# A change to a kernel

A Trainium2 kernel in raw Bass for eight cores. Each change is traced through the code before it is run; then its result is given, and at the end why.

## The inputs

From the reference program:

~~~python
kernel_name = 'mk_seq_postln_d1_jaxref_1024_7c282a'
def setup_inputs(seed: int = 0):
    np.random.seed(seed)
    _w = jnp.asarray
    def _L0_attn_setup():
        import jax, jax.numpy as jnp
        import numpy as np
        DIM = 1024
        NUM_HEADS = 16
        NUM_KV_HEADS = 2
        HEAD_DIM = DIM // NUM_HEADS
        REPEATS = NUM_HEADS // NUM_KV_HEADS
        WINDOW = 256
        HALF = WINDOW // 2
        BATCH, SEQ = (2, 2048)
        key = jax.random.key(seed)
        ks = jax.random.split(key, 9)
        sc = 1.0 / np.sqrt(DIM)
        return {'x': jax.random.normal(ks[0], (BATCH, SEQ, DIM), jnp.float32), 'Wq': jax.random.normal(ks[1], (DIM, NUM_HEADS * HEAD_DIM), jnp.float32) * sc, 'bq': jax.random.normal(ks[2], (NUM_HEADS * HEAD_DIM,), jnp.float32) * 0.01, 'Wk': jax.random.normal(ks[3], (DIM, NUM_KV_HEADS * HEAD_DIM), jnp.float32) * sc, 'bk': jax.random.normal(ks[4], (NUM_KV_HEADS * HEAD_DIM,), jnp.float32) * 0.01, 'Wv': jax.random.normal(ks[5], (DIM, NUM_KV_HEADS * HEAD_DIM), jnp.float32) * sc, 'bv': jax.random.normal(ks[6], (NUM_KV_HEADS * HEAD_DIM,), jnp.float32) * 0.01, 'Wo': jax.random.normal(ks[7], (DIM, DIM), jnp.float32) * sc, 'bo': jax.random.normal(ks[8], (DIM,), jnp.float32) * 0.01}
    _L0_attn_in = _L0_attn_setup()
    def _L0_ffn_setup():
        import jax, jax.numpy as jnp
        import numpy as np
        OUT_FEATURES = 512
        IN_FEATURES = 512
        def _unfold_tt(G1, G2):
            W = jnp.einsum('abcd,cefg->abefdg', G1, G2)
            return W.reshape(OUT_FEATURES, IN_FEATURES)
        key = jax.random.key(seed)
        ks = jax.random.split(key, 5)
        std = np.sqrt(2.0 / IN_FEATURES).astype(np.float32)
        x = jax.random.normal(ks[0], (8, 4096, 2 * IN_FEATURES), dtype=jnp.float32)
        G1_R = jax.random.uniform(ks[1], (1, 32, 4, 32), jnp.float32, -std, std)
        G2_R = jax.random.uniform(ks[2], (4, 16, 1, 16), jnp.float32, -std, std)
        G1_I = jax.random.uniform(ks[3], (1, 32, 4, 32), jnp.float32, -std, std)
        G2_I = jax.random.uniform(ks[4], (4, 16, 1, 16), jnp.float32, -std, std)
        bias_real = jnp.zeros((OUT_FEATURES,), jnp.float32)
        bias_imag = jnp.zeros((OUT_FEATURES,), jnp.float32)
        return {'x': x, 'G1_R': G1_R, 'G2_R': G2_R, 'G1_I': G1_I, 'G2_I': G2_I, 'bias_real': bias_real, 'bias_imag': bias_imag}
    _L0_ffn_in = _L0_ffn_setup()
    _d = {
        "L0_attn_x": _L0_attn_in["x"],
        "L0_attn_Wq": _L0_attn_in["Wq"],
        "L0_attn_bq": _L0_attn_in["bq"],
        "L0_attn_Wk": _L0_attn_in["Wk"],
        "L0_attn_bk": _L0_attn_in["bk"],
        "L0_attn_Wv": _L0_attn_in["Wv"],
        "L0_attn_bv": _L0_attn_in["bv"],
        "L0_attn_Wo": _L0_attn_in["Wo"],
        "L0_attn_bo": _L0_attn_in["bo"],
        "L0_ffn_G1_R": _L0_ffn_in["G1_R"],
        "L0_ffn_G2_R": _L0_ffn_in["G2_R"],
        "L0_ffn_G1_I": _L0_ffn_in["G1_I"],
        "L0_ffn_G2_I": _L0_ffn_in["G2_I"],
        "L0_ffn_bias_real": _L0_ffn_in["bias_real"],
        "L0_ffn_bias_imag": _L0_ffn_in["bias_imag"],
    }
    _x0 = _d["L0_attn_x"]
    _d["L0_attn_x"] = jax.random.normal(jax.random.fold_in(jax.random.key(seed), 1), (16, 2048, 1024), dtype=_x0.dtype)
    del _x0
    return _d
~~~

## The kernel

This version passes the check below. Parts that the changes do not touch are left out, as marked.

~~~python
import numpy as np
import ml_dtypes
import concourse.bass as bass
import concourse.mybir as mybir
from concourse.ap import AP
from concourse.bass_utils import run_bass_kernel_spmd
F32 = mybir.dt.float32
BF16 = mybir.dt.bfloat16
AF = mybir.ActivationFunctionType
ALU = mybir.AluOpType
D = 1024
NT = 32
SEQT = 16
NG = 8
Q_END = NT - 4
K3 = Q_END - 4
XW = 1536
EPS = 1e-5
SHIFT = -32.0
KTW = 18 * 128
VBW = 18 * 130
BLOCKS = [0, 2, 1]
EXPOS = {0: 0, 2: 2048, 1: 4096}
# ... lines 24 to 33 left out
def build_nc():
    nc = bass.Bass("TRN2", target_bir_lowering=False)
    def dram_in(name, shape, dt=F32):
        return nc.dram_tensor(name, shape, dt, kind="ExternalInput").ap()
    x_d = dram_in("x", [NT * 128, D])
    xt_d = dram_in("xt", [NT * 128, D])
    wq_d = dram_in("wq", [128, 8 * D])
    bq_d = dram_in("bq", [128, 8])
    wk_d = dram_in("wk", [128, D])
    bk_d = dram_in("bk", [128, 1])
    wv_d = dram_in("wv", [128, D])
    bv_d = dram_in("bv", [128])
    wo_d = dram_in("wo", [128, 8 * D])
    bo_d = dram_in("bo", [D])
    g_d = dram_in("g", [128, 576])
    beta_d = dram_in("beta", [D])
    mask_d = dram_in("mask", [128, 256], BF16)
    dmask_d = dram_in("dmask", [128, 512], BF16)
    ident_d = dram_in("ident", [128, 128], BF16)
    y_d = nc.dram_tensor("y", [NT * 128, D], F32, kind="ExternalOutput").ap()
    def sb(name, cols, dt):
        return nc.alloc_sbuf_tensor(name, [128, cols], dt).ap()
    wq_sb = sb("wq_sb", 8192, BF16)
    wo_sb = sb("wo_sb", 8192, BF16)
    wk_sb = sb("wk_sb", 1024, BF16)
    wv_sb = sb("wv_sb", 1024, BF16)
# ... lines 60 to 62 left out
    wd = sb("wd", 2048, BF16)
    wsn = sb("wsn", 2048, BF16)
    XT = sb("XT", 2 * 4096, BF16)
    QT = sb("QT", 2 * 4096, BF16)
    KT = sb("KT", 2 * KTW, BF16)
    VB = sb("VB", 2 * VBW, BF16)
    EX = sb("EX", 2 * 6144, BF16)
    attn = sb("attn", 2 * D, BF16)
    attnT = sb("attnT", 2 * D, BF16)
    xr = sb("xr", 4 * D, F32)
    x1 = sb("x1", 2 * D, BF16)
    x1T = sb("x1T", 2 * XW, BF16)
    xb = sb("xb", 4 * D, F32)
# ... lines 76 to 86 left out
    nm2 = sb("nm2", 4, F32)
    nb1 = sb("nb1", 4, F32)
    nb2 = sb("nb2", 4, F32)
    bq_sb = sb("bq_sb", 8, F32)
    bk_sb = sb("bk_sb", 1, F32)
    bv_b = sb("bv_b", 128, F32)
    bo_b = sb("bo_b", D, F32)
    beta_b = sb("beta_b", D, F32)
    shift = sb("shift", 1, F32)
    eps = sb("eps", 1, F32)
    mask = sb("mask_s", 256, BF16)
    dmask = sb("dmask_s", 512, BF16)
    ident = sb("ident_s", 128, BF16)
    gb = sb("gb", 576, BF16)
    gexp = xb.bitcast(BF16)
    pS = nc.alloc_psum_tensor("pS", [128, 2048], F32).ap()
    pW = nc.alloc_psum_tensor("pW", [128, 2048], F32).ap()
    def ap(base, offset, dims):
        return AP(base.tensor, offset, dims)
    def sem(name):
        return nc.alloc_semaphore(name)
    d_dmask = sem("d_dmask")
    d_const = sem("d_const")
    d_ident = sem("d_ident")
    d_mask = sem("d_mask")
    d_bo = sem("d_bo")
    d_beta = sem("d_beta")
    d_gates = sem("d_gates")
    d_wk = sem("d_wk")
    d_x0 = [sem(f"d_x0_{i}") for i in range(2)]
    act_h = sem("act_h")
    d_wv = sem("d_wv")
    d_wq = [sem(f"d_wq{i}") for i in range(8)]
    d_wo = [sem("d_wo0"), sem("d_wo1")]
    d_xr = [sem(f"d_xr{i}") for i in range(4)]
    d_y = [sem(f"d_y{i}") for i in range(4)]
    d_xt = [sem(f"d_xt{i}") for i in range(8)]
    d_at = [sem(f"d_at{i}") for i in range(2)]
    d_x1t = [sem(f"d_x1t{i}") for i in range(2)]
    pe_w = sem("pe_w")
    pe_s = sem("pe_s")
    pe_a = sem("pe_a")
    act_w = sem("act_w")
# ... lines 130 to 138 left out
    dve_w = sem("dve_w")
# ... lines 140 to 148 left out
    gp_i = sem("gp_i")
    gp_r = sem("gp_r")
    gp_b = sem("gp_b")
    gp_x1 = sem("gp_x1")
    head = [("K", 0), ("V", 0), ("Q", 0), ("Q", 1), ("Q", 2)] + [("G", n) for n in range(4, 8)] + [("Q", n) for n in range(3, 8)]
    wlist = [(u, (n % 4,)) for n, u in enumerate(head)]
    for i in range(NT):
        g, j = i // 4, i % 4
        p, o, r = i - 1, i - 2, i - 4
        S = [(("S", 3 * i + k), (4, 5, 6, 7)) for k in range(3)]
        A = [(("A", 2 * p + k), (2, 3)) for k in range(2)] if p >= 0 else []
        Q = [(("Q", n), (b,)) for n, b in q_chunks(i)]
        V = [(("V", (g + 1) * 4 + j), (2,))]
        K = [(("K", g + 1), (3,))] if j == 0 else []
        if r < 0:
            O = [(("O", 2 * o + k), (k,)) for k in range(2)] if o >= 0 else []
            if i == 0:
                G = [(("G", n), ((n + 2) % 4,)) for n in range(4)]
                wlist += G[:2] + S[:1] + Q[:1] + S[1:2] + Q[1:] + V + S[2:] + K + G[2:]
            elif i == 1:
                wlist += S[:1] + A[:1] + Q[:1] + S[1:2] + A[1:] + Q[1:2] + S[2:] + Q[2:] + V
            elif i == 2:
# ... lines 171 to 173 left out
        elif i < Q_END:
            F = [(("F", 2 * r), (2,)), (("F", 2 * r + 1), (3,)), (("H", r), (1,))]
            O = [(("O", 2 * o + k), (k,)) for k in range(2)]
            wlist += S[:1] + A[:1] + Q[:1] + A[1:] + Q[1:] + S[1:2] + F + S[2:] + O[:1] + V + K + O[1:]
        else:
            F = [(("F", 2 * r + k), (k,)) for k in range(2)]
            O = [(("O", 2 * o + k), (k,)) for k in range(2)]
# ... lines 181 to 187 left out
    wpos, wbank, wempty, wfree = {}, {}, {}, {}
# ... lines 189 to 195 left out
        wbank[u] = banks[0]
# ... lines 197 to 202 left out
    def emptied(u):
        return wempty[u]
# ... lines 205 to 210 left out
    ACT_OUT = list(range(N1))
# ... lines 212 to 217 left out
    def out_done(t):
        if t in ACT_OUT:
            return act_o, ACT_OUT.index(t) + 1
        return dve_o, t + 1 - sum(a < t for a in ACT_OUT)
    def stat_count(k, t):
        return order.index((k, t)) + 1
    def vready(t):
        return emptied(("V", 0 if t < 4 else t))
    def bank(u):
        b = wbank[u]
        return (pW if b < 4 else pS)[:, b % 4 * 512:(b % 4 + 1) * 512]
    def strided(u, offset, dims):
        b = wbank[u]
        return ap(pW if b < 4 else pS, b % 4 * 512 + offset, [[2048, 128]] + dims)
    with nc.Block() as blk:
        @blk.sync
        def _(sp):
            sp.dma_start(xb[:, 0:D], wk_d).then_inc(d_wk, 16)
            for t in range(2):
                sp.dma_start(xb[:, (t + 1) * D:(t + 2) * D],
                             xt_d[t * 128:(t + 1) * 128, :]).then_inc(d_x0[t], 16)
            sp.dma_start(bk_sb, bk_d).then_inc(d_const, 16)
            sp.dma_start(bv_b, ap(bv_d, 0, [[0, 128], [1, 128]])).then_inc(d_const, 16)
            sp.dma_start(dmask, dmask_d).then_inc(d_dmask, 16)
            sp.dma_start(bq_sb, bq_d).then_inc(d_const, 16)
            sp.wait_ge(d_xt[3], 16)
            sp.dma_start(mask, mask_d).then_inc(d_mask, 16)
            sp.dma_start(ident, ident_d).then_inc(d_ident, 16)
            def load_r(t):
                sp.dma_start(xr[:, t % 4 * D:(t % 4 + 1) * D],
                             x_d[t * 128:(t + 1) * 128, :]).then_inc(d_xr[t % 4], 16)
            def attn_t(p):
                sp.wait_ge(dve_n, 2 * p + 2)
                if p >= 2:
                    sp.wait_ge(pe_w, wpos[("O", 2 * (p - 2) + 1)] + 1)
# ... lines 253 to 260 left out
            def store(r):
                sp.wait_ge(*out_done(r))
                sp.dma_start(y_d[r * 128:(r + 1) * 128, :],
                             xb[:, r % 4 * D:(r % 4 + 1) * D]).then_inc(d_y[r % 4], 16)
            sp.wait_ge(d_wo[0], 2 * 16)
            sp.dma_start(bo_b, ap(bo_d, 0, [[0, 128], [1, D]])).then_inc(d_bo, 16)
            load_r(0)
            load_r(1)
            for s in range(1, NT):
# ... lines 270 to 295 left out
        def _(gp):
            def load_x(t):
                gp.dma_start(XT[:, t % 8 * 1024:(t % 8 + 1) * 1024],
                             xt_d[t * 128:(t + 1) * 128, :]).then_inc(d_xt[t % 8], 16)
            gp.dma_start(wv_sb, wv_d).then_inc(d_wv, 16)
            load_x(2)
            load_x(3)
            for t in range(8):
                gp.dma_start(wq_sb[:, t * 1024:(t + 1) * 1024],
                             wq_d[:, t * 1024:(t + 1) * 1024]).then_inc(d_wq[t], 16)
                if t == 0:
                    gp.dma_start(gb, g_d).then_inc(d_gates, 16)
            for t in range(4, 8):
                load_x(t)
            for h in range(2):
                for q in range(2):
                    o = h * 4096 + q * 2048
                    gp.dma_start(wo_sb[:, o:o + 2048], wo_d[:, o:o + 2048]).then_inc(d_wo[h], 16)
            gp.memset(KT[:, 0:128], 0.0)
            gp.memset(KT[:, 17 * 128:19 * 128], 0.0)
            gp.memset(KT[:, 35 * 128:36 * 128], 0.0).then_inc(gp_i, 1)
            for i in range(NT + 3):
                t = i + 8
                if t < NT:
                    gp.wait_ge(pe_w, wpos[("V", t - 8 if t >= 12 else 0)] + 1)
                    gp.wait_ge(pe_w, wpos[("Q", (t // 4 - 2) * 8 + 7)] + 1)
                    load_x(t)
                r1, o = i - 3, i - 1
                if 0 <= r1 < NT:
                    if i == 3:
                        gp.wait_ge(d_beta, 16)
                        gp.wait_ge(pe_w, wpos[("G", 3)] + 1)
                    if r1 in GP_X1:
                        gp.wait_ge(act_r1, r1 + 1)
                        gp.wait_ge(d_x1t[r1 % 2], r1 // 2 * 16)
                        gp.tensor_scalar(x1[:, r1 % 2 * D:(r1 % 2 + 1) * D], xr[:, r1 % 4 * D:(r1 % 4 + 1) * D],
                                         mv1[:, r1 % 4 * 2:r1 % 4 * 2 + 1], rs1[:, r1 % 4:r1 % 4 + 1],
                                         ALU.subtract, ALU.mult).then_inc(gp_x1, 1)
                    gp.wait_ge(*x1_done(r1))
                    if i < NT:
                        gp.wait_ge(dve_m, 2 * i + 1)
                    if r1 >= 4:
                        gp.wait_ge(d_y[r1 % 4], r1 // 4 * 16)
                    gp.tensor_tensor(xb[:, r1 % 4 * D:(r1 % 4 + 1) * D], x1[:, r1 % 2 * D:(r1 % 2 + 1) * D],
                                     beta_b, ALU.add).then_inc(gp_b, 1)
                if 0 <= o < NT:
                    if i == 1:
                        gp.wait_ge(d_bo, 16)
                    gp.wait_ge(d_xr[o % 4], (o // 4 + 1) * 16)
                    if i < NT:
                        gp.wait_ge(dve_m, 2 * i + 2)
                    gp.tensor_tensor(xr[:, o % 4 * D:(o % 4 + 1) * D], xr[:, o % 4 * D:(o % 4 + 1) * D],
                                     bo_b, ALU.add).then_inc(gp_r, 1)
        @blk.tensor
        def _(pe):
            def take_w(u):
                for done, n in sorted(wfree[u], key=lambda f: f[1]):
                    pe.wait_ge(done, n)
                return bank(u)
            def gates(n):
                m, dc = n // 4, n % 4
                if dc == 0:
                    pe.wait_ge(d_gates, 16)
                    pe.wait_ge(dve_g, 2 - m)
                p = take_w(("G", n))
                product = gexp if m == 0 else EX
                for e in range(16):
                    i = pe.matmul(p[:, e * 32:(e + 1) * 32],
                                  product[:, e * 512 + dc * 128:e * 512 + (dc + 1) * 128],
                                  gb[:, m * 32:(m + 1) * 32], start=True, stop=True)
                i.then_inc(pe_w, 1)
            def rhs_x(g, c):
                return ap(XT, g % 2 * 4096 + c * 128, [[8192, 128], [1024, 4], [1, 128]])
            def k_proj(g):
                p = take_w(("K", g))
                for c in range(8):
                    i = pe.matmul(p, wk_sb[:, c * 128:(c + 1) * 128], rhs_x(g, c), start=c == 0, stop=c == 7)
                i.then_inc(pe_w, 1)
            def v_tile(p, col, t):
                for c in range(8):
                    i = pe.matmul(p[:, col:col + 128],
                                  XT[:, t // 4 % 2 * 4096 + t % 4 * 1024 + c * 128:
                                     t // 4 % 2 * 4096 + t % 4 * 1024 + (c + 1) * 128],
                                  wv_sb[:, c * 128:(c + 1) * 128], start=c == 0, stop=c == 7)
                return i
            def q_proj(n):
                g, t = n // 8, n % 8
                p = take_w(("Q", n))
                for c in range(8):
                    i = pe.matmul(p, wq_sb[:, t * 1024 + c * 128:t * 1024 + (c + 1) * 128], rhs_x(g, c),
                                  start=c == 0, stop=c == 7)
                i.then_inc(pe_w, 1)
            def scores(s, k):
                c = BLOCKS[k]
                take_w(("S", 3 * s + k))
                b, sl = s // SEQT, s % SEQT
                for pair in range(2):
                    for gq in range(2):
                        i = pe.matmul(pS[:, pair * 1024 + gq * 512:pair * 1024 + (gq + 1) * 512],
                                      KT[64 * gq:64 * gq + 64,
                                         b * KTW + (sl + c) * 128:b * KTW + (sl + c + 1) * 128],
                                      ap(QT, 64 * gq * 8192 + s // 4 % 2 * 4096 + pair * 2048 + s % 4 * 128,
                                         [[8192, 64], [512, 4], [1, 128]]),
                                      start=True, stop=True, tile_position=(64 * gq, 0))
                i.then_inc(pe_s, 1)
            def av(p, pair):
                b, sl = p // SEQT, p % SEQT
                if pair == 0:
                    pe.wait_ge(dve_m, 2 * p + 2)
                    pe.wait_ge(act_e, 3 * p + 3)
                    pe.wait_ge(*vready(min(p + 1, b * SEQT + SEQT - 1)))
                u = ("A", 2 * p + pair)
                take_w(u)
                for gq in range(2):
                    for c in range(3):
                        for hh in range(4):
                            e0 = p % 2 * 6144 + EXPOS[c] + pair * 1024 + gq * 512 + hh * 128
                            v0 = b * VBW + (sl + c) * 130 + gq * 65
                            i = pe.matmul(strided(u, gq * 512 + hh * 65, [[1, 65]]),
                                          EX[:, e0:e0 + 128], VB[:, v0:v0 + 65],
                                          start=c == 0 and hh == 0, stop=c == 2 and hh == 3)
                i.then_inc(pe_a, 1)
            def ffn(r, half):
                if half == 0:
                    if r < N1:
                        pe.wait_ge(d_x1t[r % 2], (r // 2 + 1) * 16)
                    else:
                        pe.wait_ge(*emptied(("T", 1)))
                p = take_w(("F", 2 * r + half))
                for c in range(8):
                    if half == 0:
                        w = wrt if c < 4 else witn
                    else:
                        w = wit if c < 4 else wrt
                    i = pe.matmul(p, x1T[:, r % 2 * XW + c * 128:r % 2 * XW + (c + 1) * 128],
                                  w[:, c % 4 * 512:(c % 4 + 1) * 512], start=c == 0, stop=c == 7)
                i.then_inc(pe_w, 1)
# ... lines 433 to 453 left out
            def wo(p, half):
                if half == 0:
                    if p < N1:
                        pe.wait_ge(d_at[p % 2], (p // 2 + 1) * 16)
                    else:
                        pe.wait_ge(*emptied(("T", 0)))
                if p == 0:
                    pe.wait_ge(d_wo[half], 2 * 16)
                ps = take_w(("O", 2 * p + half))
                for c in range(8):
                    i = pe.matmul(ps, attnT[:, p % 2 * D + c * 128:p % 2 * D + (c + 1) * 128],
                                  wo_sb[:, half * 4096 + c * 512:half * 4096 + (c + 1) * 512],
                                  start=c == 0, stop=c == 7)
                i.then_inc(pe_w, 1)
            pk = take_w(("K", 0))
            pv = take_w(("V", 0))
            for t in range(4):
                if t < 2:
                    pe.wait_ge(act_h, t + 2)
                else:
                    pe.wait_ge(d_xt[t], 16)
                for c in range(8):
                    i = pe.matmul(pk[:, t * 128:(t + 1) * 128], wk_sb[:, c * 128:(c + 1) * 128],
                                  XT[:, t * 1024 + c * 128:t * 1024 + (c + 1) * 128], start=c == 0, stop=c == 7)
                if t == 0:
                    pe.wait_ge(d_wv, 16)
                if t == 3:
                    i.then_inc(pe_w, 1)
                i = v_tile(pv, t * 128, t)
            i.then_inc(pe_w, 1)
            for n in range(8):
                if n == 3:
                    for m in range(4, 8):
                        gates(m)
                pe.wait_ge(d_wq[n], 16)
                q_proj(n)
            gates(0)
            gates(1)
            pe.wait_ge(dve_i, 1)
            pe.wait_ge(gp_i, 1)
            for s in range(NT):
                p, o, r = s - 1, s - 2, s - 4
# ... lines 496 to 498 left out
                if s == 0 or j == 3 and s + 1 < NT:
                    pe.wait_ge(*emptied(("K", (s + 1) // 4)))
                if j == 0 and s < Q_END:
                    new_x = [(d_xt[t % 8], (t // 8 + (1 if t % 8 >= 2 else 0)) * 16) for t in range(4 * g + 4, 4 * g + 8)]
                else:
                    new_x = []
                scores(s, 0)
                if p >= 0:
                    av(p, 0)
                if s < Q_END:
                    for landed, n in new_x:
                        pe.wait_ge(landed, n)
                    t = (g + 1) * 4 + j
                    q = [n for n, b in q_chunks(s)]
                    q_proj(q[0])
                    if s == 0:
                        scores(0, 1)
                        q_proj(q[1])
                        v_tile(take_w(("V", t)), 0, t).then_inc(pe_w, 1)
                        scores(0, 2)
                        k_proj(1)
                        gates(2)
                        gates(3)
                    elif r < 0:
                        scores(s, 1)
                        av(p, 1)
# ... lines 525 to 531 left out
                        v_tile(take_w(("V", t)), 0, t).then_inc(pe_w, 1)
# ... lines 533 to 543 left out
                        v_tile(take_w(("V", t)), 0, t).then_inc(pe_w, 1)
# ... lines 545 to 555 left out
            def transposes(n, src, slot):
                p = take_w(("T", n)).bitcast(BF16)
                for c in range(8):
                    i = pe.transpose(p[:, c * 128:(c + 1) * 128],
                                     src[:, slot * D + c * 128:slot * D + (c + 1) * 128], ident)
                i.then_inc(pe_w, 1)
            av(N1, 0)
            av(N1, 1)
            ffn(N4, 0)
            ffn(N4, 1)
            pe.wait_ge(d_ident, 16)
            pe.wait_ge(*emptied(("A", 2 * N1 + 1)))
            transposes(0, attn, N1 % 2)
            wo(N2, 0)
# ... lines 570 to 582 left out
        def _(act):
            def q_out(n):
                g, t = n // 8, n % 8
                act.wait_ge(pe_w, wpos[("Q", n)] + 1)
                if t == 0 and g >= 2:
                    act.wait_ge(pe_s, 3 * 4 * (g - 1))
                act.activation(QT[:, g % 2 * 4096 + t * 512:g % 2 * 4096 + (t + 1) * 512], bank(("Q", n)),
                               AF.Identity, bias=bq_sb[:, t:t + 1]).then_inc(act_w, 1)
            def k_out(g):
                act.wait_ge(pe_w, wpos[("K", g)] + 1)
                k0 = g // 4 * KTW + (g % 4 * 4 + 1) * 128
                act.activation(KT[:, k0:k0 + 512], bank(("K", g)), AF.Identity, bias=bk_sb).then_inc(act_w, 1)
# ... lines 595 to 606 left out
            def copy_t(n, dst, slot):
                u = ("T", n)
                act.wait_ge(pe_w, wpos[u] + 1)
                act.activation(dst[:, slot:slot + D], bank(u).bitcast(BF16), AF.Copy).then_inc(act_w, 1)
# ... lines 611 to 625 left out
            def out_norm(r):
                minus_mean(r, mv2, rs2, act_r2, nm2, nb2)
                act.activation(xb[:, r % 4 * D:(r % 4 + 1) * D], xb[:, r % 4 * D:(r % 4 + 1) * D], AF.Identity,
                               bias=nb2[:, r % 4:r % 4 + 1], scale=rs2[:, r % 4:r % 4 + 1]).then_inc(act_o, 1)
            act.wait_ge(dve_i, 1)
            act.activation(nm1[:, 0:1], eps, AF.Copy)
            act.wait_ge(d_wk, 16)
            act.activation(wk_sb, xb[:, 0:D], AF.Copy).then_inc(act_h, 1)
            for t in range(2):
                act.wait_ge(d_x0[t], 16)
                act.activation(XT[:, t * D:(t + 1) * D], xb[:, (t + 1) * D:(t + 2) * D], AF.Copy).then_inc(act_h, 1)
            act.wait_ge(d_const, 3 * 16)
            k_out(0)
            for n in range(8):
                q_out(n)
            n_ln = 0
            for s in range(NT):
# ... lines 643 to 692 left out
        def _(v):
            def gate_products(m):
                if m == 0:
                    out = ap(gexp, 0, [[8192, 128], [512, 16], [16, 32], [1, 16]])
                else:
                    out = ap(EX, 0, [[2 * 6144, 128], [512, 16], [16, 32], [1, 16]])
                v.tensor_tensor(out, ap(gb, 64 + m * 256, [[576, 128], [16, 16], [0, 32], [1, 16]]),
                                ap(dmask, 0, [[512, 128], [0, 16], [16, 32], [1, 16]]),
                                ALU.mult).then_inc(dve_g, 1)
            def gate_out(n):
                m, dc = n // 4, n % 4
                v.wait_ge(pe_w, wpos[("G", n)] + 1)
                v.tensor_copy(ap(wrt if m == 0 else wit, dc * 512, [[2048, 128], [16, 32], [1, 16]]),
                              ap(pW, wbank[("G", n)] * 512, [[2048, 128], [1, 32], [32, 16]])).then_inc(dve_w, 1)
            def v_out(t, n):
                u = ("V", t)
                v.wait_ge(pe_w, wpos[u] + 1)
                v0 = t // SEQT * VBW + (t % SEQT + 1) * 130
                v.tensor_tensor(ap(VB, v0, [[2 * VBW, 128], [130, n], [65, 2], [1, 64]]),
                                ap(pW, wbank[u] * 512, [[2048, 128], [128, n], [64, 2], [1, 64]]),
                                ap(bv_b, 0, [[128, 128], [0, n], [64, 2], [1, 64]]),
                                ALU.add).then_inc(dve_w, 1)
            def masked(s, k):
                v.wait_ge(act_e, 3 * s + k + 1)
                e = ap(EX, s % 2 * 6144 + 2048 * k, [[2 * 6144, 128], [128, 16], [1, 128]])
                v.tensor_tensor(e, e, ap(mask, k * 128, [[256, 128], [0, 16], [1, 128]]),
                                ALU.mult).then_inc(dve_m, 1)
            def norm(p, pair):
                n = 2 * p + pair + 1
                u = ("A", 2 * p + pair)
                v.wait_ge(pe_a, n)
                rec = Rrec[:, pair * 8:(pair + 1) * 8]
                v.reciprocal(ap(Rrec, pair * 8, [[16, 128], [4, 2], [1, 4]]),
                             strided(u, 64, [[512, 2], [65, 4]])).then_inc(dve_rc, 1)
                v.wait_ge(dve_rc, n)
                if pair == 0 and p >= 2:
                    v.wait_ge(d_at[p % 2], p // 2 * 16)
                v.tensor_tensor(ap(attn, p % 2 * D + pair * 256, [[2 * D, 128], [512, 2], [64, 4], [1, 64]]),
                                strided(u, 0, [[512, 2], [65, 4], [1, 64]]),
                                ap(Rrec, pair * 8, [[16, 128], [4, 2], [1, 4], [0, 64]]),
                                ALU.mult).then_inc(dve_n, 1)
            def residual(u, buf, slot, half, ready, n):
                if half == 0:
                    v.wait_ge(ready, n)
                v.wait_ge(pe_w, wpos[u] + 1)
                b0 = slot * D + half * 512
                v.tensor_tensor(buf[:, b0:b0 + 512], bank(u), buf[:, b0:b0 + 512], ALU.add).then_inc(dve_w, 1)
            def stats(u, buf, slot, half, st):
                v.wait_ge(*emptied(u))
                b0 = slot * D + half * 512
                return v.bn_stats(st[:, half * 6:(half + 1) * 6], buf[:, b0:b0 + 512])
            def aggregate(st, mv, r, done):
                v.bn_aggr(mv[:, r % 4 * 2:r % 4 * 2 + 2], st[:, 0:12]).then_inc(done, 1)
            v.memset(shift, SHIFT)
            v.memset(eps, EPS)
            for b0, n in ((0, 2), (17 * 130, 4), (35 * 130, 2)):
                v.memset(ap(VB, b0, [[2 * VBW, 128], [65, n], [1, 64]]), 0.0)
            v.memset(ap(VB, 64, [[2 * VBW, 128], [65, 72]]), 1.0).then_inc(dve_i, 1)
            v.wait_ge(d_const, 3 * 16)
            v_out(0, 4)
            v.wait_ge(gp_i, 1)
            v.wait_ge(d_gates, 16)
            v.wait_ge(d_dmask, 16)
            gate_products(1)
            for n in range(4, 8):
                gate_out(n)
            gate_products(0)
            for dc in range(4):
                v.wait_ge(*emptied(("G", 4 + dc)))
                v.tensor_scalar(witn[:, dc * 512:(dc + 1) * 512], wit[:, dc * 512:(dc + 1) * 512],
                                -1.0, None, ALU.mult).then_inc(dve_g, 1)
            v.wait_ge(d_mask, 16)
            def f_residual(r, half):
                residual(("F", 2 * r + half), xb, r % 4, half, gp_b, r + 1)
            def x_sum(r):
                v.wait_ge(d_x1t[r % 2], (r // 2 + 1) * 16)
                x0 = r % 2 * XW
                v.tensor_tensor(x1T[:, x0 + 1024:x0 + 1536], x1T[:, x0:x0 + 512], x1T[:, x0 + 512:x0 + 1024],
                                ALU.add).then_inc(dve_xs, 1)
# ... lines 772 to 784 left out
            def f_stats(r, half):
                if half == 0 and r >= 1:
                    v.wait_ge(dve_v2, r)
                i = stats(("H", r) if r < K3 else ("F", 2 * r + half), xb, r % 4, half, st2)
                if half == 1:
                    i.then_inc(dve_st, 1)
                    v.wait_ge(dve_st, stat_count(2, r))
                    if r - 4 in ACT_OUT:
                        v.wait_ge(*out_done(r - 4))
                    aggregate(st2, mv2, r, dve_v2)
            def o_residual(p, half):
                residual(("O", 2 * p + half), xr, p % 4, half, gp_r, p + 1)
# ... lines 797 to 812 left out
            def out_norm(r, c0, c1):
                v.wait_ge(act_r2, r + 1)
                v.tensor_scalar(xb[:, r % 4 * D + c0:r % 4 * D + c1], xb[:, r % 4 * D + c0:r % 4 * D + c1],
                                mv2[:, r % 4 * 2:r % 4 * 2 + 1], rs2[:, r % 4:r % 4 + 1],
                                ALU.subtract, ALU.mult).then_inc(dve_o, 1)
            for s in range(NT):
# ... lines 819 to 822 left out
                    f_stats(r - 1, 1)
                if p >= 0:
                    norm(p, 0)
                if s == 0:
                    gate_out(0)
                    gate_out(1)
                if s < Q_END:
                    masked(s, 0)
                    if p >= 0:
# ... lines 832 to 834 left out
                    if r < 0:
# ... lines 836 to 841 left out
                        if s == 3:
                            o_residual(o, 0)
                        v_out((g + 1) * 4 + j, 1)
                        if s == 0:
                            gate_out(2)
                            gate_out(3)
                        if o == 0:
                            o_residual(o, 0)
                        if o >= 0:
# ... lines 851 to 919 left out
def _consts():
    bf = ml_dtypes.bfloat16
    p = np.arange(128)
    f = np.arange(128)
    left = (p[:, None] >= f[None, :]).astype(np.float32)
    dmask = ((p[:, None] % 32) == (np.arange(512)[None, :] // 16)).astype(np.float32)
    return dict(ident=np.eye(128, dtype=np.float32).astype(bf),
                mask=np.concatenate([left, 1.0 - left], axis=1).astype(bf),
                dmask=dmask.astype(bf))
def _in_maps(L0_attn_x, L0_attn_Wq, L0_attn_bq, L0_attn_Wk, L0_attn_bk,
             L0_attn_Wv, L0_attn_bv, L0_attn_Wo, L0_attn_bo,
             L0_ffn_G1_R, L0_ffn_G2_R, L0_ffn_G1_I, L0_ffn_G2_I,
             L0_ffn_bias_real, L0_ffn_bias_imag):
    def arr(a):
        return np.asarray(a, dtype=np.float32)
    def con(a):
        return np.ascontiguousarray(a)
    x = con(arr(L0_attn_x))
    def by_part(w):
        return w.reshape(8, 128, w.shape[1]).transpose(1, 0, 2)
    perm = np.concatenate([np.concatenate([np.arange(64 * t, 64 * t + 64),
                                           np.arange(512 + 64 * t, 512 + 64 * t + 64)])
                           for t in range(8)])
    shared = dict(
        wq=con(by_part(arr(L0_attn_Wq)[:, perm]).reshape(128, 8, 8, 128).transpose(0, 2, 1, 3).reshape(128, 8192)),
        bq=con(arr(L0_attn_bq)[perm].reshape(8, 128).T),
        wk=con(by_part(arr(L0_attn_Wk)).reshape(128, 1024)), bk=con(arr(L0_attn_bk).reshape(128, 1)),
        wv=con(by_part(arr(L0_attn_Wv)).reshape(128, 1024)), bv=con(arr(L0_attn_bv)),
        wo=con(by_part(arr(L0_attn_Wo)).reshape(128, 8, 2, 512).transpose(0, 2, 1, 3).reshape(128, 8192)), bo=con(arr(L0_attn_bo)),
        g=con(np.concatenate([arr(L0_ffn_G1_R).reshape(32, 128).T, arr(L0_ffn_G1_I).reshape(32, 128).T,
                              np.repeat(arr(L0_ffn_G2_R).reshape(4, 256), 32, axis=0),
                              np.repeat(arr(L0_ffn_G2_I).reshape(4, 256), 32, axis=0)], axis=1)),
        beta=con(np.concatenate([arr(L0_ffn_bias_real), arr(L0_ffn_bias_imag)])),
        **_consts())
    xt = x.reshape(8, NT, 128, 8, 128).transpose(0, 1, 4, 3, 2).reshape(8, NT * 128, D)
    return [dict(x=con(x[2 * c:2 * c + 2].reshape(4096, 1024)), xt=con(xt[c]), **shared) for c in range(8)]
def kernel(**inputs):
    nc = build_nc()
    in_maps = _in_maps(**inputs)
    res = run_bass_kernel_spmd(nc, in_maps, core_ids=list(range(8)))
    out = np.concatenate([r["y"].reshape(2, 2048, 1024) for r in res.results], axis=0)
    return out
~~~

## The check

Each version is built for the chip and then run in the instruction-level simulator with its race detector on. The run must end, and the outputs must be finite and agree with the reference within bounds. A version can fail by a data race, a semaphore race, a deadlock, NaN or inf, wrong values, a read of memory that it has not written, or a refusal by the build. The simulator fills memory that was never written with NaN and refuses most reads of bytes that still belong to an earlier tile.

## Change 1, to the kernel above

~~~diff
--- before.py
+++ after.py
@@ -38,18 +38,13 @@
     x_d = dram_in("x", [NT * 128, D])
     xt_d = dram_in("xt", [NT * 128, D])
     wq_d = dram_in("wq", [128, 8 * D])
-    bq_d = dram_in("bq", [128, 8])
     wk_d = dram_in("wk", [128, D])
-    bk_d = dram_in("bk", [128, 1])
     wv_d = dram_in("wv", [128, D])
-    bv_d = dram_in("bv", [128])
     wo_d = dram_in("wo", [128, 8 * D])
     bo_d = dram_in("bo", [D])
-    g_d = dram_in("g", [128, 576])
+    cst_d = dram_in("cst", [128, 713])
     beta_d = dram_in("beta", [D])
-    mask_d = dram_in("mask", [128, 256], BF16)
-    dmask_d = dram_in("dmask", [128, 512], BF16)
-    ident_d = dram_in("ident", [128, 128], BF16)
+    tables_d = dram_in("tables", [128, 896], BF16)
     y_d = nc.dram_tensor("y", [NT * 128, D], F32, kind="ExternalOutput").ap()
     def sb(name, cols, dt):
         return nc.alloc_sbuf_tensor(name, [128, cols], dt).ap()
@@ -87,34 +82,37 @@
     nm2 = sb("nm2", 4, F32)
     nb1 = sb("nb1", 4, F32)
     nb2 = sb("nb2", 4, F32)
-    bq_sb = sb("bq_sb", 8, F32)
-    bk_sb = sb("bk_sb", 1, F32)
-    bv_b = sb("bv_b", 128, F32)
+    cst = sb("cst_s", 713, F32)
+    bq_sb = cst[:, 576:584]
+    bk_sb = cst[:, 584:585]
     bo_b = sb("bo_b", D, F32)
     beta_b = sb("beta_b", D, F32)
     shift = sb("shift", 1, F32)
     eps = sb("eps", 1, F32)
-    mask = sb("mask_s", 256, BF16)
-    dmask = sb("dmask_s", 512, BF16)
-    ident = sb("ident_s", 128, BF16)
+    tables = sb("tables_s", 896, BF16)
+    ident = tables[:, 768:896]
     gb = sb("gb", 576, BF16)
-    gexp = xb.bitcast(BF16)
+    EXf = EX.bitcast(F32)
+    st_wk = wd.bitcast(F32)
+    st_x = [xb[:, t * D:(t + 1) * D] for t in range(4)]
+    st_wq = [xr[:, t * D:(t + 1) * D] for t in range(4)]
+    st_wq += [EXf[:, 4096:5120], EXf[:, 5120:6144], attn.bitcast(F32), attnT.bitcast(F32)]
+    st_wv = x1.bitcast(F32)
     pS = nc.alloc_psum_tensor("pS", [128, 2048], F32).ap()
     pW = nc.alloc_psum_tensor("pW", [128, 2048], F32).ap()
     def ap(base, offset, dims):
         return AP(base.tensor, offset, dims)
     def sem(name):
         return nc.alloc_semaphore(name)
-    d_dmask = sem("d_dmask")
-    d_const = sem("d_const")
-    d_ident = sem("d_ident")
-    d_mask = sem("d_mask")
+    d_cst = sem("d_cst")
+    d_tables = sem("d_tables")
     d_bo = sem("d_bo")
     d_beta = sem("d_beta")
-    d_gates = sem("d_gates")
     d_wk = sem("d_wk")
-    d_x0 = [sem(f"d_x0_{i}") for i in range(2)]
+    d_x0 = [sem(f"d_x0_{i}") for i in range(4)]
     act_h = sem("act_h")
+    dve_h = sem("dve_h")
+    dve_gb = sem("dve_gb")
     d_wv = sem("d_wv")
     d_wq = [sem(f"d_wq{i}") for i in range(8)]
     d_wo = [sem("d_wo0"), sem("d_wo1")]
@@ -150,8 +148,9 @@
     gp_r = sem("gp_r")
     gp_b = sem("gp_b")
     gp_x1 = sem("gp_x1")
-    head = [("K", 0), ("V", 0), ("Q", 0), ("Q", 1), ("Q", 2)] + [("G", n) for n in range(4, 8)] + [("Q", n) for n in range(3, 8)]
-    wlist = [(u, (n % 4,)) for n, u in enumerate(head)]
+    wlist = [(("K", 0), (0,))] + [(("G", 4 + n), (1 + n,)) for n in range(4)]
+    wlist += [(("G", n), (b,)) for n, b in enumerate((5, 6, 7, 4))]
+    wlist += [(("Q", n), ((n + 1) % 4,)) for n in range(8)] + [(("V", 0), (1,))]
     for i in range(NT):
         g, j = i // 4, i % 4
         p, o, r = i - 1, i - 2, i - 4
@@ -163,8 +162,7 @@
         if r < 0:
             O = [(("O", 2 * o + k), (k,)) for k in range(2)] if o >= 0 else []
             if i == 0:
-                G = [(("G", n), ((n + 2) % 4,)) for n in range(4)]
-                wlist += G[:2] + S[:1] + Q[:1] + S[1:2] + Q[1:] + V + S[2:] + K + G[2:]
+                wlist += S[:1] + Q[:1] + S[1:2] + Q[1:] + V + S[2:] + K
             elif i == 1:
                 wlist += S[:1] + A[:1] + Q[:1] + S[1:2] + A[1:] + Q[1:2] + S[2:] + Q[2:] + V
             elif i == 2:
@@ -232,17 +230,14 @@
     with nc.Block() as blk:
         @blk.sync
         def _(sp):
-            sp.dma_start(xb[:, 0:D], wk_d).then_inc(d_wk, 16)
-            for t in range(2):
-                sp.dma_start(xb[:, (t + 1) * D:(t + 2) * D],
-                             xt_d[t * 128:(t + 1) * 128, :]).then_inc(d_x0[t], 16)
-            sp.dma_start(bk_sb, bk_d).then_inc(d_const, 16)
-            sp.dma_start(bv_b, ap(bv_d, 0, [[0, 128], [1, 128]])).then_inc(d_const, 16)
-            sp.dma_start(dmask, dmask_d).then_inc(d_dmask, 16)
-            sp.dma_start(bq_sb, bq_d).then_inc(d_const, 16)
-            sp.wait_ge(d_xt[3], 16)
-            sp.dma_start(mask, mask_d).then_inc(d_mask, 16)
-            sp.dma_start(ident, ident_d).then_inc(d_ident, 16)
+            sp.dma_start(cst, cst_d).then_inc(d_cst, 16)
+            sp.dma_start(tables, tables_d).then_inc(d_tables, 16)
+            sp.dma_start(st_wk, wk_d).then_inc(d_wk, 16)
+            for t in range(4):
+                sp.dma_start(st_x[t], xt_d[t * 128:(t + 1) * 128, :]).then_inc(d_x0[t], 16)
+            for n in range(8):
+                sp.dma_start(st_wq[n], wq_d[:, n * 1024:(n + 1) * 1024]).then_inc(d_wq[n], 16)
+            sp.dma_start(st_wv, wv_d).then_inc(d_wv, 16)
             def load_r(t):
                 sp.dma_start(xr[:, t % 4 * D:(t % 4 + 1) * D],
                              x_d[t * 128:(t + 1) * 128, :]).then_inc(d_xr[t % 4], 16)
@@ -263,6 +258,8 @@
                 sp.dma_start(y_d[r * 128:(r + 1) * 128, :],
                              xb[:, r % 4 * D:(r % 4 + 1) * D]).then_inc(d_y[r % 4], 16)
             sp.wait_ge(d_wo[0], 2 * 16)
+            sp.wait_ge(act_h, 9)
+            sp.wait_ge(dve_h, 5)
             sp.dma_start(bo_b, ap(bo_d, 0, [[0, 128], [1, D]])).then_inc(d_bo, 16)
             load_r(0)
             load_r(1)
@@ -297,23 +294,17 @@
             def load_x(t):
                 gp.dma_start(XT[:, t % 8 * 1024:(t % 8 + 1) * 1024],
                              xt_d[t * 128:(t + 1) * 128, :]).then_inc(d_xt[t % 8], 16)
-            gp.dma_start(wv_sb, wv_d).then_inc(d_wv, 16)
-            load_x(2)
-            load_x(3)
-            for t in range(8):
-                gp.dma_start(wq_sb[:, t * 1024:(t + 1) * 1024],
-                             wq_d[:, t * 1024:(t + 1) * 1024]).then_inc(d_wq[t], 16)
-                if t == 0:
-                    gp.dma_start(gb, g_d).then_inc(d_gates, 16)
+            gp.memset(KT[:, 0:128], 0.0)
+            gp.memset(KT[:, 17 * 128:19 * 128], 0.0)
+            gp.memset(KT[:, 35 * 128:36 * 128], 0.0).then_inc(gp_i, 1)
+            gp.wait_ge(d_wq[6], 16)
             for t in range(4, 8):
                 load_x(t)
+            gp.wait_ge(pe_w, wpos[("G", 3)] + 1)
             for h in range(2):
                 for q in range(2):
                     o = h * 4096 + q * 2048
                     gp.dma_start(wo_sb[:, o:o + 2048], wo_d[:, o:o + 2048]).then_inc(d_wo[h], 16)
-            gp.memset(KT[:, 0:128], 0.0)
-            gp.memset(KT[:, 17 * 128:19 * 128], 0.0)
-            gp.memset(KT[:, 35 * 128:36 * 128], 0.0).then_inc(gp_i, 1)
             for i in range(NT + 3):
                 t = i + 8
                 if t < NT:
@@ -324,7 +315,6 @@
                 if 0 <= r1 < NT:
                     if i == 3:
                         gp.wait_ge(d_beta, 16)
-                        gp.wait_ge(pe_w, wpos[("G", 3)] + 1)
                     if r1 in GP_X1:
                         gp.wait_ge(act_r1, r1 + 1)
                         gp.wait_ge(d_x1t[r1 % 2], r1 // 2 * 16)
@@ -355,10 +345,9 @@
             def gates(n):
                 m, dc = n // 4, n % 4
                 if dc == 0:
-                    pe.wait_ge(d_gates, 16)
                     pe.wait_ge(dve_g, 2 - m)
                 p = take_w(("G", n))
-                product = gexp if m == 0 else EX
+                product = wo_sb if m == 0 else EX
                 for e in range(16):
                     i = pe.matmul(p[:, e * 32:(e + 1) * 32],
                                   product[:, e * 512 + dc * 128:e * 512 + (dc + 1) * 128],
@@ -466,29 +455,30 @@
                                   start=c == 0, stop=c == 7)
                 i.then_inc(pe_w, 1)
             pk = take_w(("K", 0))
-            pv = take_w(("V", 0))
-            for t in range(4):
-                if t < 2:
-                    pe.wait_ge(act_h, t + 2)
-                else:
-                    pe.wait_ge(d_xt[t], 16)
+            def k_tile(t):
+                pe.wait_ge(act_h, t + 2)
                 for c in range(8):
                     i = pe.matmul(pk[:, t * 128:(t + 1) * 128], wk_sb[:, c * 128:(c + 1) * 128],
                                   XT[:, t * 1024 + c * 128:t * 1024 + (c + 1) * 128], start=c == 0, stop=c == 7)
-                if t == 0:
-                    pe.wait_ge(d_wv, 16)
-                if t == 3:
-                    i.then_inc(pe_w, 1)
-                i = v_tile(pv, t * 128, t)
-            i.then_inc(pe_w, 1)
+                return i
+            k_tile(0)
+            k_tile(1)
+            for m in range(4, 8):
+                gates(m)
+            k_tile(2)
+            k_tile(3).then_inc(pe_w, 1)
+            for m in range(4):
+                gates(m)
             for n in range(8):
-                if n == 3:
-                    for m in range(4, 8):
-                        gates(m)
-                pe.wait_ge(d_wq[n], 16)
+                if n % 2 == 0:
+                    pe.wait_ge(act_h, 6 + n // 2)
+                else:
+                    pe.wait_ge(dve_h, (n + 1) // 2)
                 q_proj(n)
-            gates(0)
-            gates(1)
+            pe.wait_ge(dve_h, 5)
+            pv = take_w(("V", 0))
+            v_tile(pv, 0, 0)
+            v_tile(pv, 128, 1)
             pe.wait_ge(dve_i, 1)
             pe.wait_ge(gp_i, 1)
             for s in range(NT):
@@ -499,10 +489,13 @@
                 if s == 0 or j == 3 and s + 1 < NT:
                     pe.wait_ge(*emptied(("K", (s + 1) // 4)))
                 if j == 0 and s < Q_END:
-                    new_x = [(d_xt[t % 8], (t // 8 + (1 if t % 8 >= 2 else 0)) * 16) for t in range(4 * g + 4, 4 * g + 8)]
+                    new_x = [(d_xt[t % 8], (t // 8 + (1 if t % 8 >= 4 else 0)) * 16) for t in range(4 * g + 4, 4 * g + 8)]
                 else:
                     new_x = []
                 scores(s, 0)
+                if s == 0:
+                    v_tile(pv, 256, 2)
+                    v_tile(pv, 384, 3).then_inc(pe_w, 1)
                 if p >= 0:
                     av(p, 0)
                 if s < Q_END:
@@ -517,8 +510,6 @@
                         v_tile(take_w(("V", t)), 0, t).then_inc(pe_w, 1)
                         scores(0, 2)
                         k_proj(1)
-                        gates(2)
-                        gates(3)
                     elif r < 0:
                         scores(s, 1)
                         av(p, 1)
@@ -563,7 +554,6 @@
             av(N1, 1)
             ffn(N4, 0)
             ffn(N4, 1)
-            pe.wait_ge(d_ident, 16)
             pe.wait_ge(*emptied(("A", 2 * N1 + 1)))
             transposes(0, attn, N1 % 2)
             wo(N2, 0)
@@ -630,13 +620,24 @@
             act.wait_ge(dve_i, 1)
             act.activation(nm1[:, 0:1], eps, AF.Copy)
             act.wait_ge(d_wk, 16)
-            act.activation(wk_sb, xb[:, 0:D], AF.Copy).then_inc(act_h, 1)
-            for t in range(2):
+            act.activation(wk_sb, st_wk, AF.Copy).then_inc(act_h, 1)
+            for t in range(4):
                 act.wait_ge(d_x0[t], 16)
-                act.activation(XT[:, t * D:(t + 1) * D], xb[:, (t + 1) * D:(t + 2) * D], AF.Copy).then_inc(act_h, 1)
-            act.wait_ge(d_const, 3 * 16)
+                act.activation(XT[:, t * D:(t + 1) * D], st_x[t], AF.Copy).then_inc(act_h, 1)
+            def cast_wq(n):
+                act.wait_ge(d_wq[n], 16)
+                act.activation(wq_sb[:, n * 1024:(n + 1) * 1024], st_wq[n], AF.Copy).then_inc(act_h, 1)
+            cast_wq(0)
+            act.wait_ge(d_cst, 16)
             k_out(0)
-            for n in range(8):
+            cast_wq(2)
+            q_out(0)
+            q_out(1)
+            cast_wq(4)
+            q_out(2)
+            q_out(3)
+            cast_wq(6)
+            for n in range(4, 8):
                 q_out(n)
             n_ln = 0
             for s in range(NT):
@@ -693,29 +694,29 @@
         def _(v):
             def gate_products(m):
                 if m == 0:
-                    out = ap(gexp, 0, [[8192, 128], [512, 16], [16, 32], [1, 16]])
+                    out = ap(wo_sb, 0, [[8192, 128], [512, 16], [16, 32], [1, 16]])
                 else:
                     out = ap(EX, 0, [[2 * 6144, 128], [512, 16], [16, 32], [1, 16]])
                 v.tensor_tensor(out, ap(gb, 64 + m * 256, [[576, 128], [16, 16], [0, 32], [1, 16]]),
-                                ap(dmask, 0, [[512, 128], [0, 16], [16, 32], [1, 16]]),
+                                ap(tables, 0, [[896, 128], [0, 16], [16, 32], [1, 16]]),
                                 ALU.mult).then_inc(dve_g, 1)
             def gate_out(n):
                 m, dc = n // 4, n % 4
                 v.wait_ge(pe_w, wpos[("G", n)] + 1)
                 v.tensor_copy(ap(wrt if m == 0 else wit, dc * 512, [[2048, 128], [16, 32], [1, 16]]),
-                              ap(pW, wbank[("G", n)] * 512, [[2048, 128], [1, 32], [32, 16]])).then_inc(dve_w, 1)
+                              strided(("G", n), 0, [[1, 32], [32, 16]])).then_inc(dve_w, 1)
             def v_out(t, n):
                 u = ("V", t)
                 v.wait_ge(pe_w, wpos[u] + 1)
                 v0 = t // SEQT * VBW + (t % SEQT + 1) * 130
                 v.tensor_tensor(ap(VB, v0, [[2 * VBW, 128], [130, n], [65, 2], [1, 64]]),
                                 ap(pW, wbank[u] * 512, [[2048, 128], [128, n], [64, 2], [1, 64]]),
-                                ap(bv_b, 0, [[128, 128], [0, n], [64, 2], [1, 64]]),
+                                ap(cst, 585, [[713, 128], [0, n], [64, 2], [1, 64]]),
                                 ALU.add).then_inc(dve_w, 1)
             def masked(s, k):
                 v.wait_ge(act_e, 3 * s + k + 1)
                 e = ap(EX, s % 2 * 6144 + 2048 * k, [[2 * 6144, 128], [128, 16], [1, 128]])
-                v.tensor_tensor(e, e, ap(mask, k * 128, [[256, 128], [0, 16], [1, 128]]),
+                v.tensor_tensor(e, e, ap(tables, 512 + k * 128, [[896, 128], [0, 16], [1, 128]]),
                                 ALU.mult).then_inc(dve_m, 1)
             def norm(p, pair):
                 n = 2 * p + pair + 1
@@ -748,20 +749,33 @@
             for b0, n in ((0, 2), (17 * 130, 4), (35 * 130, 2)):
                 v.memset(ap(VB, b0, [[2 * VBW, 128], [65, n], [1, 64]]), 0.0)
             v.memset(ap(VB, 64, [[2 * VBW, 128], [65, 72]]), 1.0).then_inc(dve_i, 1)
-            v.wait_ge(d_const, 3 * 16)
-            v_out(0, 4)
-            v.wait_ge(gp_i, 1)
-            v.wait_ge(d_gates, 16)
-            v.wait_ge(d_dmask, 16)
+            v.wait_ge(d_cst, 16)
+            v.tensor_copy(gb, cst[:, 0:576]).then_inc(dve_gb, 1)
+            v.wait_ge(d_tables, 16)
+            v.wait_ge(dve_gb, 1)
             gate_products(1)
-            for n in range(4, 8):
+            gate_products(0)
+            def cast(dst, src, landed):
+                v.wait_ge(landed, 16)
+                v.tensor_copy(dst, src).then_inc(dve_h, 1)
+            def cast_wq(n):
+                cast(wq_sb[:, n * 1024:(n + 1) * 1024], st_wq[n], d_wq[n])
+            gate_out(4)
+            gate_out(5)
+            cast_wq(1)
+            gate_out(6)
+            gate_out(7)
+            cast_wq(3)
+            for n in range(4):
                 gate_out(n)
-            gate_products(0)
+            cast_wq(5)
+            cast_wq(7)
+            cast(wv_sb, st_wv, d_wv)
             for dc in range(4):
                 v.wait_ge(*emptied(("G", 4 + dc)))
                 v.tensor_scalar(witn[:, dc * 512:(dc + 1) * 512], wit[:, dc * 512:(dc + 1) * 512],
                                 -1.0, None, ALU.mult).then_inc(dve_g, 1)
-            v.wait_ge(d_mask, 16)
+            v_out(0, 4)
             def f_residual(r, half):
                 residual(("F", 2 * r + half), xb, r % 4, half, gp_b, r + 1)
             def x_sum(r):
@@ -823,9 +837,6 @@
                     f_stats(r - 1, 1)
                 if p >= 0:
                     norm(p, 0)
-                if s == 0:
-                    gate_out(0)
-                    gate_out(1)
                 if s < Q_END:
                     masked(s, 0)
                     if p >= 0:
@@ -842,9 +853,6 @@
                         if s == 3:
                             o_residual(o, 0)
                         v_out((g + 1) * 4 + j, 1)
-                        if s == 0:
-                            gate_out(2)
-                            gate_out(3)
                         if o == 0:
                             o_residual(o, 0)
                         if o >= 0:
@@ -923,9 +931,7 @@
     f = np.arange(128)
     left = (p[:, None] >= f[None, :]).astype(np.float32)
     dmask = ((p[:, None] % 32) == (np.arange(512)[None, :] // 16)).astype(np.float32)
-    return dict(ident=np.eye(128, dtype=np.float32).astype(bf),
-                mask=np.concatenate([left, 1.0 - left], axis=1).astype(bf),
-                dmask=dmask.astype(bf))
+    return dict(tables=np.concatenate([dmask, left, 1.0 - left, np.eye(128, dtype=np.float32)], axis=1).astype(bf))
 def _in_maps(L0_attn_x, L0_attn_Wq, L0_attn_bq, L0_attn_Wk, L0_attn_bk,
              L0_attn_Wv, L0_attn_bv, L0_attn_Wo, L0_attn_bo,
              L0_ffn_G1_R, L0_ffn_G2_R, L0_ffn_G1_I, L0_ffn_G2_I,
@@ -942,13 +948,14 @@
                            for t in range(8)])
     shared = dict(
         wq=con(by_part(arr(L0_attn_Wq)[:, perm]).reshape(128, 8, 8, 128).transpose(0, 2, 1, 3).reshape(128, 8192)),
-        bq=con(arr(L0_attn_bq)[perm].reshape(8, 128).T),
-        wk=con(by_part(arr(L0_attn_Wk)).reshape(128, 1024)), bk=con(arr(L0_attn_bk).reshape(128, 1)),
-        wv=con(by_part(arr(L0_attn_Wv)).reshape(128, 1024)), bv=con(arr(L0_attn_bv)),
+        wk=con(by_part(arr(L0_attn_Wk)).reshape(128, 1024)),
+        wv=con(by_part(arr(L0_attn_Wv)).reshape(128, 1024)),
         wo=con(by_part(arr(L0_attn_Wo)).reshape(128, 8, 2, 512).transpose(0, 2, 1, 3).reshape(128, 8192)), bo=con(arr(L0_attn_bo)),
-        g=con(np.concatenate([arr(L0_ffn_G1_R).reshape(32, 128).T, arr(L0_ffn_G1_I).reshape(32, 128).T,
+        cst=con(np.concatenate([arr(L0_ffn_G1_R).reshape(32, 128).T, arr(L0_ffn_G1_I).reshape(32, 128).T,
                               np.repeat(arr(L0_ffn_G2_R).reshape(4, 256), 32, axis=0),
-                              np.repeat(arr(L0_ffn_G2_I).reshape(4, 256), 32, axis=0)], axis=1)),
+                              np.repeat(arr(L0_ffn_G2_I).reshape(4, 256), 32, axis=0),
+                                arr(L0_attn_bq)[perm].reshape(8, 128).T, arr(L0_attn_bk).reshape(128, 1),
+                                np.broadcast_to(arr(L0_attn_bv), (128, 128))], axis=1)),
         beta=con(np.concatenate([arr(L0_ffn_bias_real), arr(L0_ffn_bias_imag)])),
         **_consts())
     xt = x.reshape(8, NT, 128, 8, 128).transpose(0, 1, 4, 3, 2).reshape(8, NT * 128, D)
~~~

### Trace

1. The diff in its own order.
- DRAM inputs: `bq`, `bk`, `bv` and `g` become `cst` [128, 713] F32. `mask`, `dmask` and `ident` become `tables` [128, 896] BF16.
- SBUF: `cst_s`, `tables_s`, and staging views over `wd`, `xb`, `xr`, `EX`, `attn`, `attnT` and `x1`.
- Semaphores: `d_cst`, `d_tables`, `dve_h` and `dve_gb` are added, `d_x0` grows to four; `d_const`, `d_gates`, `d_mask`, `d_dmask` and `d_ident` go.
- `wlist`: K0 bank 0; G4..G7 banks 1..4; G0..G3 banks 5, 6, 7, 4; Q0..Q7 banks (n+1)%4; V0 bank 1. G leaves trip 0.
- Sync: F32 loads into staging; `act_h` 9 and `dve_h` 5 before `load_r`.
- GpSimd: memsets first, a `d_wq[6]` wait, a G3 wait before the `wo` loads.
- PE: `k_tile`, gates between K tiles, then Q, then V0 split around `scores(0, 0)`; new `d_xt` counts.
- ACT and DVE: casts, products in `wo_sb` and `EX`, moved gate and V evacuations.
- Host: packed arrays.

2. Offsets of the packed arrays. `cst` holds g in 0..575, bq in 576..583, bk in 584 and bv in 585..712, 713 in all. The reads `cst[:, 576:584]`, `cst[:, 584:585]` and `ap(cst, 585, [[713, 128], ...])` match. `tables` holds dmask 0..511, left 512..639, its complement 640..767 and ident 768..895. `512 + k * 128` for k = 0, 1 and `tables[:, 768:896]` agree with the concatenation.

3. Do staging views overlap live bytes? `wd.bitcast(F32)` has 1024 columns, as do `attn`, `attnT` and `x1`. `EXf` 4096..6143 is BF16 8192..12287; `gate_products(1)` writes EX 0..8191, so they are disjoint. The other product fills `wo_sb` 0..8191, and the `wo` DMAs come after `gp.wait_ge(pe_w, wpos[("G", 3)] + 1)`. Under list order that is position 8, count 9, and PE's ninth increment is G3, as step 6 counts. That reuse closes.

4. Who protects the staging before reuse? `load_r(0)` overwrites `xr` after `act_h` 9 and `dve_h` 5. ACT increments: wk 1, x tiles 2..5, wq0 6, wq2 7, wq4 8, wq6 9. DVE increments: wq1 1, wq3 2, wq5 3, wq7 4, wv 5. PE asks for `6 + n // 2` (6, 7, 8, 9) and `(n + 1) // 2` (1, 2, 3, 4), then 5. All match. Exp of trip 1 writes EX slot 1 behind PE scores, which follow PE's waits on `act_h` 9 and `dve_h` 5. `norm(0, ...)` writes `attn` behind `pe_a`, past the same PE waits.

5. `d_xt` counts. GpSimd loads only tiles 4..7 at first, so tile 4 gives semaphore 4 the value 16: `t // 8 + 1` = 1. Tile 8 gives semaphore 0 its first 16: 8//8 + 0 = 1. Tile 12 gives semaphore 4 32: 1 + 1 = 2. Tile 31 on semaphore 7 needs 64: 3 + 1 = 4. The counts fit `(1 if t % 8 >= 4 else 0)`.

6. Does the issue order on PE match `wlist`, from which every `wpos[u] + 1` threshold on `pe_w` comes? The lines that fill `wpos` are left out, but `wlist` is the printed order they have to work from. It begins K0, G4, G5, G6, G7, G0, G1, G2, G3, Q0. PE runs `k_tile(0)`, `k_tile(1)`, then `gates(m)` for 4..7, each with `i.then_inc(pe_w, 1)`, then `k_tile(2)` and only then `k_tile(3).then_inc(pe_w, 1)`. The increments are therefore G4 = 1, G5 = 2, G6 = 3, G7 = 4, K0 = 5, G0 = 6, ..., G3 = 9, Q0 = 10.
In list order K0 sits at 0, G4 at 1 and G7 at 4. In the version before, K0 at 0 was also PE's first increment, Q2 was followed by G4..G7, and so on: list and issue agreed everywhere in the head. Here they disagree for five entries.

7. Consequences for the gates. `gate_out(4)` waits for 2, met after G5, which is merely late. `gate_out(7)` waits for 5, met after K0. These four waits are safe. G0 at position 5 waits for 6, which is exact, and everything later agrees: Q0 for 10, V0 for 18 after Q7.

8. Consequence for K0. `k_out(0)` does `act.wait_ge(pe_w, wpos[("K", g)] + 1)`, which is `pe_w >= 1`. The first increment is the last matmul of `gates(4)`. The Trainium skill (the TensorE page) has MATMULs completing in program order, so at that value only `k_tile(0)` and `k_tile(1)` are known to be in bank 0. Columns 256..511 come from `k_tile(2)` and `k_tile(3)`, issued after `gates(7)`.

9. Can another wait supply the missing order? Before `k_out(0)` ACT waits on `dve_i`, `d_wk`, `d_x0[0..3]`, `d_wq[0]` and `d_cst`. None depends on `k_tile(2)` or `k_tile(3)`. In the other direction, PE waits for `act_h` 4 and 5 ahead of those tiles, and ACT posts both before `cast_wq(0)`; they release PE and say nothing about its end. After `act_h` 5, ACT has one 1024-column cast before it reads the bank. PE may still be in gates 5..7, 48 matmuls, or in the K tiles.
So the read `act.activation(KT[...], bank(("K", 0)), ...)` and the writes of `pk[:, 256:512]` have no edge between them, in the same bank and all four quadrants. The Trainium skill's PSUM page describes a TensorE write beside a ScalarE read of one bank and quadrant as a collision, which the hardware does not arbitrate.

10. Remaining places. Deadlock: `gates(4)` needs `dve_g` 1, then `gates(0)` needs 2; DVE does both products before any PE-dependent wait. G3 reuses bank 4 after `gate_out(7)`, whose count 5 arrives with K0, issued before G0. ACT's `q_out(1)` needs Q1, which needs wq1 from DVE after `gate_out(5)`; PE posts that count first. V0 needs bank 1 after `q_out(4)`, which follows `cast_wq(6)`, and its DMA waits on nothing. No cycle appears. `gb` is written with `dve_gb` and waited for before the products; PE reads it behind `dve_g`.

11. Weighing. One fault stands: K0 is listed before G4..G7 but posts its count after them, so `k_out(0)` is released four increments early. The unordered pair exists on every schedule; whether the bytes read are incomplete depends on timing, and whether that would show as a refused read, NaN from unwritten PSUM or bad keys is left open. A deadlock is not expected. With the race detector on, the forecast is a data race on PSUM bank 0 between ScalarE's read and the last K matmuls. The left-out filling of `wpos` is the remaining doubt.

Verdict before the run: it fails with a data race (chance of passing: 8 in 100).

### Result

The version failed with a data race.

~~~text
PsumBankConflict: PSUM bank conflict (core 0): Activation READ(pW) and the earlier PE WRITE(pW) both use PSUM bank 4, partitions 0-31, and nothing orders them: the earlier instruction is PE instruction #96 and engine Activation is only synchronized with PE instructions through #32.
Prior Instruction I-770 :  PE Matmult out=[dt.float32@pW_set+384:[[2048, 128], [1, 128]]] in=[dt.bfloat16@XT_set+3968:[[8192, 128], [1, 128]], dt.bfloat16@wk_sb_set+896:[[1024, 128], [1, 128]]] start_tensor_calc=False stop_tensor_calc=True tile_size=(128, 128) tile_position=(0, 0)  update:S[pe_w]++1
Current Instruction I-5242 : ACT Activation out=[dt.bfloat16@KT_set+128:[[4608, 128], [1, 512]]] in=[dt.float32@pW_set:[[2048, 128], [1, 512]], dt.float32@cst_s_set+584:[[713, 128], [1, 1]], 1, 0] func=ActivationFunctionType.Identity  update:S[act_w]++1
~~~

## Trying a fix

Steps 6 and 8 found it: PE #32 ends `gates(4)`, and #96, at `pW+384`, ends `k_tile(3)`. `pW`'s first bank, bank 0 of `wlist`, is the message's bank 4. A repair can list K0 after G7, so `k_out(0)` waits for count 5; reordering PE would undo the interleaving.

~~~diff
--- before.py
+++ after.py
@@ -149,5 +149,5 @@
     gp_b = sem("gp_b")
     gp_x1 = sem("gp_x1")
-    wlist = [(("K", 0), (0,))] + [(("G", 4 + n), (1 + n,)) for n in range(4)]
+    wlist = [(("G", 4 + n), (1 + n,)) for n in range(4)] + [(("K", 0), (0,))]
     wlist += [(("G", n), (b,)) for n, b in enumerate((5, 6, 7, 4))]
     wlist += [(("Q", n), ((n + 1) % 4,)) for n in range(8)] + [(("V", 0), (1,))]
~~~

The list now gives G4..G7 counts 1..4 and K0 count 5, as PE posts them, so `k_out(0)` waits for `k_tile(3)`. Banks and each evacuating engine's own order stay: ACT still takes K0 before Q0, DVE still takes G4 first. K0 needs nothing from its own evacuation, so no cycle arises. The remaining risk is a second race on a staging buffer, perhaps `wd`, whose later use is partly left out. Chance of passing: 86 in 100.

The patched version passed the check.

The run confirms the reordered list: with K0 behind G7 the check passes, and the race on `wd` that the forecast feared did not appear. It cures the fault. The edit adds no instruction and keeps PE's order, so no overlap or part of the change is given up; `gate_out(4)` to `gate_out(7)` even wait for one count fewer each. The patched version was not run on a chip.

## Why change 1 failed

The deciding rule comes from the code: a threshold taken from a list position is exact only where the list matches the order in which PE increments `pe_w`. An entry listed before its increment is posted, as K0 was, releases its reader too early; one listed after it, as G4..G7 were, makes its reader wait for a later count, which was safe here. Before the change the first increment was K0's own, after its last tile, which protected `k_out(0)`. The PSUM page has colliding accesses in one bank and quadrant raise an error with wrong data, so a chip would be exposed to harm (not run).

The trace in hindsight. The forecast of the trace was right, and steps 6 and 8 decided it. Step 6 rested on the left-out filling of `wpos`; the message's synchronization point and the patched version's pass both bear that reading out. Step 11's "NaN from unwritten PSUM or bad keys" stays not run, since the detector stopped first. Step 10's expectation of no cycle is supported by the patched version, which keeps the rest of the code; there the four early gates have thresholds 1 to 4, so the "count 5" that step 10 gives `gate_out(7)` becomes 4.

To carry over. When a change reorders matmul groups whose wait counts come from positions in a list, write the engine's actual sequence of `then_inc` beside that list and compare entry by entry, placing a group split across others where its increment is issued.
